# A change to a kernel

A Trainium2 kernel in Tile for eight cores. Each change is traced through the code before it is run; then its result is given, and at the end why.

## The reference

~~~python
import numpy as np
import jax
import jax.numpy as jnp
def _softmax(x, axis=-1):
    return jax.nn.softmax(x, axis=axis)
def _gelu(x):
    return jax.nn.gelu(x, approximate=True)
def _silu(x):
    return jax.nn.silu(x)
def _sigmoid(x):
    return jax.nn.sigmoid(x)
def _layernorm(x, axis=-1, eps=1e-05):
    m = jnp.mean(x, axis=axis, keepdims=True)
    v = jnp.var(x, axis=axis, keepdims=True)
    return (x - m) / jnp.sqrt(v + eps)
def _scatter_add(tgt, idx, src, axis=0):
    return tgt.at[idx].add(src)
def _segment_sum(src, seg, n):
    return jax.ops.segment_sum(src, seg, n)
kernel_name = 'mk_xattn_ffn_d1_seqx_r4_90878f'
def setup_float32(seed: int=0):
    np.random.seed(seed)
    _w = jnp.asarray
    def _rec_inputs():
        import jax
        import jax.numpy as jnp
        _rk = jax.random.key(0)
        x = -0.0002928 + 1 * jax.random.normal(jax.random.fold_in(_rk, 1), (32, 112, 256), jnp.float32)
        _lenS = 112 - jax.random.randint(jax.random.fold_in(_rk, 7), (32,), 0, max(1, 112 // 4) + 1, jnp.int32)
        _lenS2 = 375 - jax.random.randint(jax.random.fold_in(_rk, 8), (32,), 0, max(1, 375 // 4) + 1, jnp.int32)
        _ctx_768P = jax.random.normal(jax.random.fold_in(_rk, 11), (32, 16, 192), jnp.float32)
        _ctx_768c = jax.random.dirichlet(jax.random.fold_in(_rk, 511), 0.3 * jnp.ones((16,), jnp.float32), (32, 375))
        _ctx_768t = jnp.einsum('bsk,bkd->bsd', _ctx_768c, _ctx_768P)
        _ctx_768t = _ctx_768t * jax.lax.rsqrt(jnp.mean(jnp.square(_ctx_768t)) + 1e-12) * 0.953939
        ctx_768 = 2.09791e-05 + 1.00001 * (_ctx_768t + 0.3 * jax.random.normal(jax.random.fold_in(_rk, 611), (32, 375, 192), jnp.float32))
        return (x, ctx_768)
    x, ctx_768 = _rec_inputs()
    def _L0_xattn_setup():
        import jax, jax.numpy as jnp
        import numpy as np
        B, LQ, LKV = (2, 512, 512)
        C, CTX, H, DK = (256, 192, 16, 64)
        SCALE = DK ** (-0.5)
        key = jax.random.key(0)
        kx, ky, kq, kkv, kp, kb = jax.random.split(key, 6)
        return {'x': jax.random.normal(kx, (B, LQ, C), dtype=jnp.float32), 'y': jax.random.normal(ky, (B, LKV, CTX), dtype=jnp.float32), 'Wq': jax.random.normal(kq, (C, H * DK), dtype=jnp.float32) * C ** (-0.5), 'Wkv': jax.random.normal(kkv, (CTX, 2 * H * DK), dtype=jnp.float32) * CTX ** (-0.5), 'Wproj': jax.random.normal(kp, (H * DK, C), dtype=jnp.float32) * (H * DK) ** (-0.5), 'bproj': jax.random.normal(kb, (C,), dtype=jnp.float32) * 0.01}
    _L0_xattn_all = _L0_xattn_setup()
    _L0_xattn_in = {k: v for k, v in _L0_xattn_all.items() if k in ('Wq', 'Wkv', 'Wproj', 'bproj')}
    del _L0_xattn_all
    def _L0_ffn_setup():
        import jax, jax.numpy as jnp
        import numpy as np
        FF_DIM = 512
        TOP_K = 2
        key = jax.random.key(0)
        k1, k2, k3, k4 = jax.random.split(key, 4)
        B, S, D, E, F = (2, 512, 256, 8, FF_DIM)
        std = 0.006
        return {'x': jax.random.normal(k1, (B, S, D), dtype=jnp.float32), 'gate_w': jax.random.normal(k2, (D, E), dtype=jnp.float32) * 0.02, 'gate_up_w': jax.random.normal(k3, (E, D, 2 * F), dtype=jnp.float32) * std, 'down_w': jax.random.normal(k4, (E, F, D), dtype=jnp.float32) * std}
    _L0_ffn_all = _L0_ffn_setup()
    _L0_ffn_in = {k: v for k, v in _L0_ffn_all.items() if k in ('gate_w', 'gate_up_w', 'down_w')}
    del _L0_ffn_all
    return {'x': x, 'ctx_768': ctx_768, 'L0_xattn_Wq': _L0_xattn_in['Wq'], 'L0_xattn_Wkv': _L0_xattn_in['Wkv'], 'L0_xattn_Wproj': _L0_xattn_in['Wproj'], 'L0_xattn_bproj': _L0_xattn_in['bproj'], 'L0_ffn_gate_w': _L0_ffn_in['gate_w'], 'L0_ffn_gate_up_w': _L0_ffn_in['gate_up_w'], 'L0_ffn_down_w': _L0_ffn_in['down_w']}
def reference_float32(x, ctx_768, L0_xattn_Wq, L0_xattn_Wkv, L0_xattn_Wproj, L0_xattn_bproj, L0_ffn_gate_w, L0_ffn_gate_up_w, L0_ffn_down_w):
    import jax
    import jax.numpy as jnp
    def _L0_xattn_ref(x, y, Wq, Wkv, Wproj, bproj):
        import jax, jax.numpy as jnp
        import numpy as np
        B, LQ, LKV = (2, 512, 512)
        C, CTX, H, DK = (256, 192, 16, 64)
        SCALE = DK ** (-0.5)
        b, lq, _ = x.shape
        lkv = y.shape[1]
        q = (x @ Wq).reshape(b, lq, H, DK).transpose(0, 2, 1, 3)
        kv = (y @ Wkv).reshape(b, lkv, 2, H, DK).transpose(2, 0, 3, 1, 4)
        k, v = (kv[0], kv[1])
        atten = jax.nn.softmax(jnp.einsum('bhid,bhjd->bhij', q, k) * SCALE, axis=-1)
        res = jnp.einsum('bhij,bhjd->bhid', atten, v)
        res = res.transpose(0, 2, 1, 3).reshape(b, lq, H * DK)
        out = res @ Wproj + bproj
        return out
    def _L0_ffn_ref(x, gate_w, gate_up_w, down_w):
        import jax, jax.numpy as jnp
        import numpy as np
        FF_DIM = 512
        TOP_K = 2
        B, S, D = x.shape
        E = gate_up_w.shape[0]
        F = down_w.shape[1]
        x_flat = x.reshape(B * S, D)
        router_logits = x_flat @ gate_w
        router_probs = jax.nn.softmax(router_logits, axis=-1)
        top_k_probs, top_k_idx = jax.lax.top_k(router_probs, TOP_K)
        top_k_probs = top_k_probs / jnp.sum(top_k_probs, axis=-1, keepdims=True)
        gate_up = jnp.einsum('nd,edh->enh', x_flat, gate_up_w)
        gate_out = gate_up[..., :F]
        up_out = gate_up[..., F:]
        hidden = jax.nn.silu(gate_out) * up_out
        expert_out = jnp.einsum('enf,efd->end', hidden, down_w)
        out_t = jnp.transpose(expert_out, (1, 0, 2))
        sel = jnp.take_along_axis(out_t, top_k_idx[:, :, None], axis=1)
        output = jnp.sum(sel * top_k_probs[:, :, None], axis=1)
        return output.reshape(B, S, D)
    x = x + _L0_xattn_ref(_layernorm(x, axis=-1), ctx_768, L0_xattn_Wq, L0_xattn_Wkv, L0_xattn_Wproj, L0_xattn_bproj)
    x = x + _L0_ffn_ref(_layernorm(x, axis=-1), L0_ffn_gate_w, L0_ffn_gate_up_w, L0_ffn_down_w)
    return x
_drawn_inputs = setup_float32
def setup_float32(seed=0):
    import zlib
    import numpy as np
    out = dict(_drawn_inputs(seed))
    spreads = {}
    factors = {'L0_xattn_bproj': 6.152,
     'L0_ffn_gate_w': 8.0,
     'L0_ffn_gate_up_w': 8.0,
     'L0_ffn_down_w': 8.0}
    for name, (base, spread) in spreads.items():
        noise = np.random.default_rng([zlib.crc32(name.encode()), seed]).standard_normal(out[name].shape)
        drawn = base * np.exp(spread * noise) if base else spread * noise
        out[name] = jnp.asarray(drawn.astype(out[name].dtype))
    for name, factor in factors.items():
        out[name] = (out[name] * factor).astype(out[name].dtype)
    return out
def setup_inputs():
    return {k: jnp.asarray(v).astype(jnp.bfloat16) for k, v in setup_float32(0).items()}
def reference(**inputs):
    out = reference_float32(**{k: v.astype(jnp.float32) for k, v in inputs.items()})
    return jax.tree.map(lambda v: v.astype(jnp.bfloat16), out)
~~~

## The kernel

This version passes the check below. Lines that stand in the diff are not repeated here, as marked.

~~~python
import concourse.bass as bass
import concourse.tile as tile
from concourse import mybir
from concourse.dve_ops import TENSOR_MUL_SAT
from concourse.masks import make_identity, make_upper_triangular
F32 = mybir.dt.float32
BF = mybir.dt.bfloat16
ALU = mybir.AluOpType
ACT = mybir.ActivationFunctionType
AX = mybir.AxisListType
PSUM = bass.MemoryType.PSUM
EPS = 1e-5
ET = mybir.EngineType
I32 = mybir.dt.int32
F16 = mybir.dt.float16
U32 = mybir.dt.uint32
CAP = 224
BIG = 3.0e38
def input_shard_spec():
    ax = ("core_a", "core_b", "hbm")
    return {"x": (ax, None, None), "ctx_768": (ax, None, None)}
def kernel(tc, ins, outs):
    nc = tc.nc
    x, y = ins["x"], ins["ctx_768"]
    wq, wkv, wpr, bpr = (ins["L0_xattn_" + k] for k in ("Wq", "Wkv", "Wproj", "bproj"))
    wg, wgu, wd = (ins["L0_ffn_" + k] for k in ("gate_w", "gate_up_w", "down_w"))
    out = outs[0]
    NB, Q, D = 4, 112, 256
    T = NB * Q
    with (
        tc.sbuf_pool(name="const", bufs=1) as const,
        tc.sbuf_pool(name="small", bufs=4) as small,
    ):
      with (
        tc.sbuf_pool(name="attn", bufs=1) as attn,
# ... lines 36 to 41 stand in the diff
        yr = y[:, :, :].rearrange("b (p j) c -> p b (j c)", j=3)
        xr = x[:, :, :].rearrange("b q d -> q b d")
        wk_sb = attn.tile([128, 3, 1024], BF, name="wk_sb")
        wv_sb = attn.tile([128, 3, 1024], BF, name="wv_sb")
        wkr = wkv[:, 0:1024].rearrange("(s p) n -> p s n", p=64)
        wvr = wkv[:, 1024:2048].rearrange("(s p) n -> p s n", p=64)
        wq_sb = attn.tile([128, 2, 1024], BF, name="wq_sb")
        wpr_sb = attn.tile([128, 8, D], BF, name="wpr_sb")
        bpr_sb = attn.tile([Q, D], BF, name="bpr_sb")
        wg_sb = const.tile([128, 2, 8], BF, name="wg_sb")
        nc.sync.dma_start(out=y_sb[:, 0:2], in_=yr[:, 0:2])
        nc.scalar.dma_start(out=wk_sb[:64, :, :512], in_=wkr[:, :, :512])
        nc.sync.dma_start(out=wk_sb[64:, :, :512], in_=wkr[:, :, :512])
        nc.scalar.dma_start(out=x_sb[:], in_=xr)
        nc.sync.dma_start(out=wk_sb[:64, :, 512:], in_=wkr[:, :, 512:])
        nc.sync.dma_start(out=wk_sb[64:, :, 512:], in_=wkr[:, :, 512:])
        nc.scalar.dma_start(out=wq_sb[:], in_=wq[:, :].rearrange("(k p) n -> p k n", p=128))
        nc.sync.dma_start(out=wv_sb[:64], in_=wvr)
        nc.sync.dma_start(out=wv_sb[64:], in_=wvr)
        nc.sync.dma_start(out=y_sb[:, 2:4], in_=yr[:, 2:4])
        nc.sync.dma_start(out=bpr_sb[:], in_=bpr[:].unsqueeze(0).broadcast_to([Q, D]))
        nc.sync.dma_start(out=wpr_sb[:], in_=wpr[:, :].rearrange("(k p) n -> p k n", p=128))
        nc.sync.dma_start(out=wg_sb[:], in_=wg[:, :].rearrange("(k p) n -> p k n", p=128))
        wgu_sb, wd_sb = [], []
        for e in range(8):
            a = const.tile([128, 2, 1024], BF, name=f"wgu{e}")
            b = const.tile([128, 4, D], BF, name=f"wd{e}")
            nc.sync.dma_start(out=a[:], in_=wgu[e].rearrange("(k p) n -> p k n", p=128))
# ... lines 70 to 98 stand in the diff
        xT = attn.tile([128, 2, T], BF, name="xT")
        qT = attn.tile([128, 8, T], BF, name="qT")
# ... lines 101 to 116 stand in the diff
            tc.manual_schedule(engines={mybir.EngineType.PE}),
        ):
            def ty(p):
                for s in range(3):
                    ps = at.tile([128, 3, 128], BF, name="ps_at")
# ... lines 122 to 136 stand in the diff
                    for i in range(2):
                        r = slice(64 * i, 64 * i + 64)
                        nc.tensor.matmul(ps[:125, i, :], lhsT=yT[r, p, s, j * 125 : j * 125 + 125], rhs=wv_sb[r, s, hf * 512 : hf * 512 + 512], start=s == 0, stop=s == 2)
                for i, f in ((0, A), (1, V)):
                    f(vv[p][:, i, j, hf * 8 : hf * 8 + 8, :64], ps[:125, i, :].rearrange("p (h d) -> p h d", d=64))
            def s_unit(b, c):
                s = pair.tile([128, 2, 512], F32, name="ps_pair")
                for j in range(3):
                    for i in range(2):
                        r = slice(64 * i, 64 * i + 64)
                        nc.tensor.matmul(s[:, i, j * Q : j * Q + Q], lhsT=kT[b // 2][r, c, b % 2, j * 125 : j * 125 + 128], rhs=qT[r, c, b * Q : b * Q + Q], start=True, stop=True)
                p = pp.tile([125, 2, 336], BF, name="p")
                nc.scalar.activation(p[:], s[:125, :, :336], ACT.Exp, scale=0.125)
                return p[:].rearrange("p i n -> p (i n)")
            def pv_unit(b, g, ps2, o_sb):
                ob = at.tile([128, 4, 65], F32, name="ps_at")
                for cc in range(2):
                    for i in range(2):
                        h = 4 * g + 2 * cc + i
                        for j in range(3):
# ... lines 157 to 165 stand in the diff
                ps = at.tile([128, 8, Q], BF, name="ps_at")
                for c in range(8):
                    nc.tensor.transpose(ps[:, c, :], of[:, c * 128 : c * 128 + 128], ident[:Q, :Q])
                A(oT[b][:], ps[:])
            def post_p(b):
                pr = at.tile([128, D], F32, name="ps_at")
# ... lines 172 to 203 stand in the diff
                nc.scalar.activation(th[:], d12[:], ACT.Tanh, scale=0.5)
                nc.gpsimd.tensor_scalar(w12[:, b, 0:1], th[:], 0.5, 0.5, ALU.mult, ALU.add)
                nc.gpsimd.tensor_scalar(w12[:, b, 1:2], th[:], -0.5, 0.5, ALU.mult, ALU.add)
# ... lines 207 to 283 stand in the diff
                        for f in range(4):
                            nc.tensor.matmul(ps[:, d, :CAP].shape_from_register(rp_[e]), lhsT=wd_sb[e][:, f, d * 128 : d * 128 + 128], rhs=h[e][:, f, :CAP].shape_from_register(rp_[e]), start=f == 0, stop=f == 3)
                    ys = yss[e % 2]
# ... lines 287 to 302 stand in the diff
                        nc.tensor.transpose(pt_ps[:Q, st, t, :], pw[:, t, st * Q : st * Q + Q], ident[:Q, :Q])
                pt = pts[g]
                V(pt, pt_ps[:Q])
                down(7)
                yield
                y_ps = at.tile([128, 4, D], BF, name="ps_at")
                for st in range(4):
                    for d in range(2):
                        nc.tensor.transpose(y_ps[:Q, st, d * 128 : d * 128 + 128], yT[:, d, st * Q : st * Q + Q], ident[:])
                y2 = y2s[g]
                A(y2[:, 0:2], y_ps[:Q, 0:2])
                V(y2[:, 2:4], y_ps[:Q, 2:4])
                yield
                rs = late.tile([Q, 2, D], BF, name=f"res{g}")
                for t in range(2):
                    cps = at.tile([128, D], F32, name="ps_at")
                    for st in range(4):
                        nc.tensor.matmul(cps[:Q], lhsT=pt[:, st, t, :], rhs=y2[:, st, :], start=st == 0, stop=st == 3)
                    nc.vector.tensor_tensor(rs[:, t, :], cps[:Q], x1[:, b0 + t, :], ALU.add)
                res.append(rs)
            oT, xt2, res = {}, {}, []
# ... lines 324 to 358 stand in the diff
            v0 = [lambda j=j, hf=hf: v_unit(0, j, hf) for hf in range(2) for j in range(3)]
            v1 = [lambda j=j, hf=hf: v_unit(1, j, hf) for hf in range(2) for j in range(3)]
            def pv(b, g):
                if g == 0:
                    osb[b] = work.tile([Q, 16, 64], BF, name="o_sb")
                pv_unit(b, g, [P[b, 2 * g], P[b, 2 * g + 1]], osb[b])
            def phase(b, units, early):
                n = len(units)
                done = 0
                for c in range(8):
                    P[b, c] = s_unit(b, c)
                    while done < min(n, ((c + 1) * n + 7) // 8):
                        units[done]()
                        done += 1
                    for f in early.get(c, []):
                        f()
            L = lambda f, *a: lambda: f(*a)
            phase(0, v0 + k1[:3], {})
            phase(1, k1[3:], {1: [L(pv, 0, 0)], 3: [L(pv, 0, 1)], 5: [L(pv, 0, 2)], 7: [L(pv, 0, 3)]})
            phase(2, v1[:3], {1: [L(pv, 1, 0), L(post_t, 0)], 3: [L(pv, 1, 1), L(post_p, 0)], 5: [L(pv, 1, 2)], 6: [L(post_x, 0)], 7: [L(pv, 1, 3), L(post_r, 0)]})
            phase(3, v1[3:], {0: [L(post_t, 1)], 1: [L(pv, 2, 0), L(post_p, 1)], 3: [L(pv, 2, 1), L(post_x, 1)], 4: [L(post_r, 1)], 5: [L(pv, 2, 2)], 6: [], 7: [L(pv, 2, 3)]})
            r0 = route(0)
            post_t(2)
            pv(3, 0)
            post_p(2)
            pv(3, 1)
            G = moe(0, *r0)
            step = lambda n=1: [next(G, None) for _ in range(n)]
            step(1)
            pv(3, 2)
            step(1)
            pv(3, 3)
            post_x(2)
            step(1)
            post_t(3)
            post_r(2)
            step(1)
            post_p(3)
            step(5)
            post_x(3)
            step(1)
            post_r(3)
            step(4)
            r1 = route(1)
            step(20)
            for _ in moe(1, *r1):
                pass
        for g in range(2):
            every = evs[g]
            with tc.collective(replica_groups=[list(range(8))], shared_outs=[every], sems=1) as cc:
                (recv,) = cc.sems
                cc.remote_dma_broadcast_einops(every, res[g][:], remote_sem=recv, repeat="R p b f -> S p R b f")
                cc.wait_inc(recv, 16, acquire=[every])
            for b, eng in ((0, nc.sync), (1, nc.scalar)):
                eng.dma_start(out=out[:, :, :].rearrange("(r g b) q d -> g b q r d", r=8, g=2)[g, b], in_=every[:, :, b, :])
~~~

## The check

Each version is built for the chip and then run in the instruction-level simulator with its race detector on. The run must end, and the outputs must be finite and agree with the reference within bounds. A version can fail by a data race, a semaphore race, a deadlock, NaN or inf, wrong values, a read of memory that it has not written, or a refusal by the build. The simulator fills memory that was never written with NaN and refuses most reads of bytes that still belong to an earlier tile. Tile gives a tile its slot at its first write; tiles of one tag take their slots in the order in which the code first writes them, while other ready work may be reordered; a deadlock over slots is found when the kernel is built.

## Change 1, to the kernel above

~~~diff
--- before.py
+++ after.py
@@ -36,6 +36,7 @@
         tc.sbuf_pool(name="work", bufs=3) as work,
         tc.sbuf_pool(name="pp", bufs=17) as pp,
         tc.sbuf_pool(name="late", bufs=1) as late,
+        tc.sbuf_pool(name="mo", bufs=1) as mo,
       ):
         x_sb = attn.tile([Q, NB, D], BF, name="x_sb")
         y_sb = attn.tile([125, NB, 576], BF, name="y_sb")
@@ -70,29 +71,28 @@
             nc.sync.dma_start(out=b[:], in_=wd[e].rearrange("(k p) n -> p k n", p=128))
             wgu_sb.append(a)
             wd_sb.append(b)
+        tri = const.tile([Q, Q], BF, name="tri")
+        ones = const.tile([Q, Q], BF, name="ones")
+        iof = attn.tile([Q, 448], F32, name="iof")
+        io448 = const.tile([Q, 448], F16, name="io448")
+        io8 = const.tile([Q, 8], F32, name="io8")
+        warm = attn.tile([128, 512], BF, name="warm")
+        nc.vector.memset(warm[:], 0.0)
         ident = const.tile([128, 128], BF, name="ident")
         make_identity(nc, ident[:])
-        mhalf = const.tile([Q, 1], F32, name="mhalf")
+        mhalf = const.tile([Q, NB], F32, name="mhalf")
         nc.gpsimd.memset(mhalf[:], -0.5)
-        tri = const.tile([Q, Q], BF, name="tri")
-        make_upper_triangular(nc, tri[:], 1.0, diag=False)
-        ones = const.tile([Q, Q], BF, name="ones")
-        nc.gpsimd.memset(ones[:], 1.0)
-        iof = const.tile([Q, 448], F32, name="iof")
-        nc.gpsimd.iota(iof[:], pattern=[[1, 448]], base=0, channel_multiplier=0, allow_small_or_imprecise_dtypes=True)
-        io448 = const.tile([Q, 448], F16, name="io448")
-        nc.gpsimd.tensor_copy(io448[:], iof[:])
-        io1 = const.tile([Q, CAP], BF, name="io1")
-        nc.gpsimd.tensor_scalar_add(io1[:], iof[:, :CAP], 1.0)
         V, A = nc.vector.tensor_copy, nc.scalar.copy
+        def rstd(dst, var):
+            nc.gpsimd.tensor_scalar_add(dst, var, EPS)
+            nc.gpsimd.tensor_tensor(dst, dst, mhalf[:, : dst.shape[1]], ALU.pow)
         def layernorm(src, dst):
             st = small.tile([Q, 6], F32, name="st")
             nc.vector.bn_stats(out=st[:], in_=src)
             mv = small.tile([Q, 2], F32, name="mv")
             nc.vector.bn_aggr(out=mv[:], in_=st[:])
             rs = small.tile([Q, 1], F32, name="rs")
-            nc.gpsimd.tensor_scalar_add(mv[:, 1:2], mv[:, 1:2], EPS)
-            nc.gpsimd.tensor_tensor(rs[:], mv[:, 1:2], mhalf[:], ALU.pow)
+            rstd(rs[:], mv[:, 1:2])
             nc.vector.tensor_scalar(dst, src, mv[:, 0:1], rs[:], ALU.subtract, ALU.mult)
         yT = attn.tile([128, 2, 3, 375], BF, name="yT")
         xb = const.tile([Q, NB, D], F32, name="xb")
@@ -101,16 +101,14 @@
         kT = [attn.tile([128, 8, 2, 384], BF, name=f"kT{p}") for p in range(2)]
         vv = [attn.tile([125, 2, 3, 16, 65], BF, name=f"vv{p}") for p in range(2)]
         x1 = const.tile([Q, NB, D], F32, name="x1")
-        xnk = const.tile([128, NB, D], BF, name="xnk")
-        nc.gpsimd.memset(xnk[96:128], 0.0)
-        pd = const.tile([128, 2, 8, CAP], BF, name="pd")
-        nc.gpsimd.memset(pd[96:128], 0.0)
-        sc = const.tile([Q, NB, 16], BF, name="sc")
-        oh = const.tile([Q, NB, 2, 8], F32, name="oh")
+        xnk = const.tile([Q, NB, D], BF, name="xnk")
+        sc = const.tile([Q, NB, 2, 8], BF, name="sc")
+        rall = const.tile([Q, NB, 16], F32, name="rall")
+        oh = const.tile([Q, NB, 2, 2, 8], BF, name="oh")
         w12 = const.tile([Q, NB, 2], F32, name="w12")
         for p in range(2):
-            nc.gpsimd.memset(kT[p][:, :, :, 375:384], 0.0)
-            nc.gpsimd.memset(vv[p][:, :, :, :, 64:65], 1.0)
+            nc.vector.memset(kT[p][:, :, :, 375:384], 0.0)
+            nc.vector.memset(vv[p][:, :, :, :, 64:65], 1.0)
         with (
             tc.tile_pool(name="pair", bufs=3, space=PSUM) as pair,
             tc.tile_pool(name="at", bufs=2, space=PSUM) as at,
@@ -122,15 +120,18 @@
                     for j in range(3):
                         for i in range(2):
                             nc.tensor.transpose(ps[64 * i : 64 * i + 64, j, :125], y_sb[:, 2 * p + i, j * 192 + s * 64 : j * 192 + s * 64 + 64], ident[:125, :125])
-                    V(yT[:, p, s, :].rearrange("p (j n) -> p j n", j=3), ps[:, :, :125])
+                    (A if s == 1 else V)(yT[:, p, s, :].rearrange("p (j n) -> p j n", j=3), ps[:, :, :125])
             def k_unit(p, c):
                 ps = pair.tile([128, 2, 512], F32, name="ps_pair")
                 for s in range(3):
                     for i in range(2):
                         r = slice(64 * i, 64 * i + 64)
                         nc.tensor.matmul(ps[:, i, :375], lhsT=wk_sb[r, s, c * 128 : c * 128 + 128], rhs=yT[r, p, s, :], start=s == 0, stop=s == 2)
-                A(kT[p][:, c, 0, :375], ps[:, 0, :375])
-                V(kT[p][:, c, 1, :375], ps[:, 1, :375])
+                if p == 0:
+                    A(kT[p][:, c, 0, :375], ps[:, 0, :375])
+                    V(kT[p][:, c, 1, :375], ps[:, 1, :375])
+                else:
+                    V(kT[p][:, c, :, :375], ps[:, :, :375])
             def v_unit(p, j, hf):
                 ps = pair.tile([128, 2, 512], F32, name="ps_pair")
                 for s in range(3):
@@ -157,9 +158,9 @@
                             o0 = i * 336 + j * Q
                             m = min(128, 672 - o0)
                             nc.tensor.matmul(ob[:m, 2 * cc + i, :], lhsT=ps2[cc][:, o0 : o0 + m], rhs=vv[b // 2][:, b % 2, j, h, :], start=j == 0, stop=j == 2)
-                rl = small.tile([Q, 4, 1], F32, name="rl")
-                nc.vector.reciprocal(rl[:], ob[:Q, :, 64:65])
-                nc.vector.tensor_tensor(o_sb[:, 4 * g : 4 * g + 4, :], ob[:Q, :, :64], rl[:].broadcast_to([Q, 4, 64]), ALU.mult)
+                rl = rall[:, b, 4 * g : 4 * g + 4].unsqueeze(2)
+                nc.vector.reciprocal(rl, ob[:Q, :, 64:65])
+                nc.vector.tensor_tensor(o_sb[:, 4 * g : 4 * g + 4, :], ob[:Q, :, :64], rl.broadcast_to([Q, 4, 64]), ALU.mult)
             def post_t(b):
                 of = osb[b][:].rearrange("q h d -> q (h d)")
                 oT[b] = work.tile([128, 8, Q], BF, name="oT")
@@ -172,32 +173,26 @@
                 for c in range(8):
                     nc.tensor.matmul(pr[:Q], lhsT=oT[b][:, c, :], rhs=wpr_sb[:, c, :], start=c == 0, stop=c == 7)
                 nc.vector.tensor_tensor(x1[:, b, :], pr[:Q], xb[:, b, :], ALU.add)
-                layernorm(x1[:, b, :], xnk[:Q, b, :])
+                layernorm(x1[:, b, :], xnk[:, b, :])
             def post_x(b):
                 ps = at.tile([128, 2, Q], BF, name="ps_at")
                 for k in range(2):
-                    nc.tensor.transpose(ps[:, k, :], xnk[:Q, b, k * 128 : k * 128 + 128], ident[:Q, :Q])
+                    nc.tensor.transpose(ps[:, k, :], xnk[:, b, k * 128 : k * 128 + 128], ident[:Q, :Q])
                 xt2[b] = work.tile([128, 2, Q], BF, name="xt2")
                 V(xt2[b][:], ps[:])
             def post_r(b):
                 lg = at.tile([128, 8], F32, name="ps_at")
                 for k in range(2):
                     nc.tensor.matmul(lg[:Q], lhsT=xt2[b][:, k, :], rhs=wg_sb[:, k, :], start=k == 0, stop=k == 1)
-                ls = small.tile([Q, 8], F32, name="ls")
-                V(ls[:], lg[:Q])
                 m8 = small.tile([Q, 8], F32, name="m8")
-                nc.vector.max(m8[:], ls[:])
+                nc.vector.max(m8[:], lg[:Q])
                 ix = small.tile([Q, 8], U32, name="ix")
-                nc.vector.max_index(ix[:], m8[:], ls[:])
-                ixf = small.tile([Q, 2], F32, name="ixf")
-                V(ixf[:], ix[:, 0:2])
-                i8 = iof[:, 0:8]
-                gt = small.tile([Q, 8], F32, name="gt")
-                for k in range(2):
-                    nc.vector.tensor_scalar(oh[:, b, k, :], i8, ixf[:, k : k + 1], None, ALU.is_equal)
-                nc.vector.tensor_scalar(gt[:], i8, ixf[:, 0:1], None, ALU.is_gt)
-                nc.vector.tensor_tensor(sc[:, b, 0:8], oh[:, b, 0, :], oh[:, b, 1, :], ALU.add)
-                nc.vector.scalar_tensor_tensor(sc[:, b, 8:16], i8, ixf[:, 1:2], gt[:], ALU.is_gt, ALU.add)
+                nc.vector.max_index(ix[:], m8[:], lg[:Q])
+                ixb = ix[:, 0:2].unsqueeze(2).broadcast_to([Q, 2, 8])
+                i8 = io8[:].unsqueeze(1).broadcast_to([Q, 2, 8])
+                nc.vector.tensor_tensor(oh[:, b, 0], i8, ixb, ALU.is_equal)
+                nc.vector.tensor_tensor(oh[:, b, 1], i8, ixb, ALU.is_gt)
+                nc.vector.tensor_tensor(sc[:, b], oh[:, b, :, 0, :], oh[:, b, :, 1, :], ALU.add)
                 d12 = small.tile([Q, 1], F32, name="d12")
                 nc.vector.tensor_tensor(d12[:], m8[:, 0:1], m8[:, 1:2], ALU.subtract)
                 th = small.tile([Q, 1], F32, name="th")
@@ -207,77 +202,74 @@
             def route(g):
                 b0, b1 = 2 * g, 2 * g + 1
                 rp = at.tile([128, 3, 16], F32, name="ps_at")
-                mm = lambda o, l, r, st, sp_: nc.tensor.matmul(o, lhsT=l[:], rhs=r, start=st, stop=sp_)
-                sl, cu = slice(0, 8), slice(8, 16)
-                mm(rp[:Q, 2, :], ones, sc[:, b0, :], True, False)
-                mm(rp[:Q, 2, :], ones, sc[:, b1, :], False, True)
-                mm(rp[:Q, 0, sl], tri, sc[:, b0, sl], True, True)
-                mm(rp[:Q, 1, sl], tri, sc[:, b1, sl], True, False)
-                mm(rp[:Q, 1, sl], ones, sc[:, b0, sl], False, True)
-                mm(rp[:Q, 0, cu], tri, sc[:, b0, sl], True, False)
-                mm(rp[:Q, 0, cu], ones, sc[:, b0, cu], False, False)
-                mm(rp[:Q, 0, cu], ones, sc[:, b1, cu], False, True)
-                mm(rp[:Q, 1, cu], tri, sc[:, b1, sl], True, False)
-                mm(rp[:Q, 1, cu], ones, sc[:, b0, sl], False, False)
-                mm(rp[:Q, 1, cu], ones, sc[:, b0, cu], False, False)
-                mm(rp[:Q, 1, cu], ones, sc[:, b1, cu], False, True)
+                f16 = lambda b: sc[:, b].rearrange("q a e -> q (a e)")
+                def mm(o, *ops):
+                    for i, (l, r) in enumerate(ops):
+                        nc.tensor.matmul(o, lhsT=l[:], rhs=r, start=i == 0, stop=i == len(ops) - 1)
+                mm(rp[:Q, 0, 8:16], (tri, sc[:, b0, 0]), (ones, sc[:, b0, 1]), (ones, sc[:, b1, 1]))
+                mm(rp[:Q, 1, 8:16], (tri, sc[:, b1, 0]), (ones, sc[:, b0, 0]), (ones, sc[:, b0, 1]), (ones, sc[:, b1, 1]))
+                mm(rp[:Q, 2, :], (ones, f16(b0)), (ones, f16(b1)))
+                po = small.tile([Q, 2, 2, 8], F32, name="po")
+                for k in range(2):
+                    nc.vector.tensor_tensor(po[:, :, k, :], rp[:Q, 0:2, 8:16], oh[:, b0 : b0 + 2, 0, k, :], ALU.mult)
+                ps = small.tile([Q, 2, 2], F32, name="pos")
+                nc.vector.tensor_reduce(ps[:], po[:], AX.X, ALU.add)
+                pw, pu = pws[g], pus[g]
+                for t in range(2):
+                    pa, pb = pabs[t]
+                    for k, p in ((0, pa), (1, pb)):
+                        nc.vector.tensor_scalar(p, io448[:], ps[:, t, k : k + 1], None, ALU.is_equal)
+                    nc.vector.tensor_tensor(pu[:, t, :], pa, pb, ALU.add)
                 cn = small.tile([1, 16], I32, name="cn")
                 nc.vector.tensor_scalar_max(cn[:, 0:8], rp[0:1, 2, 0:8], 1.0)
                 V(cn[:, 8:16], rp[0:1, 2, 8:16])
-                rk = small.tile([Q, 2, 8], F32, name="rk")
-                nc.vector.scalar_tensor_tensor(rk[:], rp[:Q, 0:2, 0:8], 1.0, sc[:, b0 : b0 + 2, 0:8], ALU.add, ALU.mult)
-                po = small.tile([Q, 2, 2, 8], F32, name="po")
-                for k in range(2):
-                    nc.vector.tensor_tensor(po[:, :, k, :], rp[:Q, 0:2, 8:16], oh[:, b0 : b0 + 2, k, :], ALU.mult)
-                ps = small.tile([Q, 2, 2], F32, name="pos")
-                nc.vector.tensor_reduce(ps[:], po[:], AX.X, ALU.add)
-                for e in range(8):
-                    for t in range(2):
-                        nc.vector.tensor_scalar(pd[:Q, t, e, :], io1[:], rk[:, t, e : e + 1], None, ALU.is_equal)
-                pw = pws[g]
                 for t in range(2):
                     pa, pb = pabs[t]
-                    for k, p in ((0, pa), (1, pb)):
-                        nc.vector.tensor_scalar(p, io448[:], ps[:, t, k : k + 1], w12[:, b0 + t, k : k + 1], ALU.is_equal, ALU.mult)
-                    nc.vector.tensor_tensor(pw[:, t, :], pa, pb, ALU.add)
-                return cn, pw
-            def moe(g, cn, pw):
+                    nc.gpsimd.tensor_scalar(pa, pa, w12[:, b0 + t, 0:1], None, ALU.mult)
+                    nc.gpsimd.tensor_scalar(pb, pb, w12[:, b0 + t, 1:2], None, ALU.mult)
+                    nc.gpsimd.tensor_tensor(pw[:, t, :], pa, pb, ALU.add)
+                return cn, pw, pu
+            def moe(g, cn, pw, pu):
                 b0 = 2 * g
+                _, off = nc.values_load_multi_w_load_instructions(cn[0:1, 8:16], engines=[ET.Pool, ET.DVE], min_val=0, max_val=448, skip_runtime_bounds_check_because="counts of the tokens of one group")
                 _, nn = nc.values_load_multi_w_load_instructions(cn[0:1, 0:8], engines=[ET.PE, ET.Activation, ET.DVE], min_val=1, max_val=CAP, skip_runtime_bounds_check_because="counts of the tokens of one group")
-                _, off = nc.values_load_multi_w_load_instructions(cn[0:1, 8:16], engines=[ET.Pool, ET.DVE], min_val=0, max_val=448, skip_runtime_bounds_check_because="counts of the tokens of one group")
-                rp_, ra, rv = [], [], []
+                rp_, ra, rv, ra4, rv4 = [], [], [], [], []
                 for e in range(8):
                     i = 8 * g + e
                     rp_.append(nc.tensor.shape_register(i))
                     ra.append(nc.scalar.shape_register(i))
-                    rv.append(nc.vector.shape_register(i))
+                    ra4.append(nc.scalar.shape_register(16 + i))
+                    rv4.append(nc.vector.shape_register(i))
                 xg, h = {}, {}
-                yT = yTs[g]
+                yT, xp = yTs[g], xps[g]
+                dp = pair.tile([128, 2, 512], F32, name="ps_pair")
+                for d in range(2):
+                    for t in range(2):
+                        nc.tensor.matmul(dp[:, d, :448], lhsT=xnk[:, b0 + t, d * 128 : d * 128 + 128], rhs=pu[:, t, :], start=t == 0, stop=t == 1)
+                V(xp[:, 0, :448], dp[:, 0, :448])
+                A(xp[:, 1, :448], dp[:, 1, :448])
                 def disp(e):
                     n = nn[e]
                     nc.tensor.move_shape([rp_[e]], [[(1, n)]])
-                    nc.vector.move_shape([rv[e]], [[(1, n), (256, 2)]])
+                    nc.vector.move_shape([rv4[e]], [[(1, n), (256, 4)]])
                     nc.scalar.move_shape([ra[e]], [[(1, n), (256, 2)]])
-                    ps = at.tile([128, 2, 256], F32, name="ps_at")
-                    for d in range(2):
-                        for t in range(2):
-                            nc.tensor.matmul(ps[:, d, :CAP].shape_from_register(rp_[e]), lhsT=xnk[:, b0 + t, d * 128 : d * 128 + 128], rhs=pd[:, t, e, :].shape_from_register(rp_[e]), start=t == 0, stop=t == 1)
-                    xg[e] = xgs[e % 2]
-                    nc.vector.tensor_copy(xg[e][:, :, :CAP].shape_from_register(rv[e]), ps[:, :, :CAP].shape_from_register(rv[e]))
-                def gu(e, hf):
-                    if hf == 0:
+                    nc.scalar.move_shape([ra4[e]], [[(1, n), (256, 4)]])
+                    xg[e] = xgs[e % 3]
+                    V(xg[e][:, :, :CAP], xp[:, :, bass.ds(off[e], CAP)])
+                def gu(e, a):
+                    if a == 0:
                         h[e] = hs[e % 2]
                     ps = pair.tile([128, 2, 512], F32, name="ps_pair")
-                    pv4 = ps[:].rearrange("p a (f n) -> p a f n", f=2)
-                    for a in range(2):
-                        for fi in range(2):
-                            f = 2 * hf + fi
-                            for k in range(2):
-                                c0 = a * 512 + f * 128
-                                nc.tensor.matmul(pv4[:, a, fi, :CAP].shape_from_register(rp_[e]), lhsT=wgu_sb[e][:, k, c0 : c0 + 128], rhs=xg[e][:, k, :CAP].shape_from_register(rp_[e]), start=k == 0, stop=k == 1)
-                    sg = sgs[(2 * e + hf) % 3]
-                    nc.scalar.activation(sg[:, :, :CAP].shape_from_register(ra[e]), pv4[:, 0, :, :CAP].shape_from_register(ra[e]), ACT.Silu)
-                    nc.vector.custom_op(TENSOR_MUL_SAT, out=h[e][:, 2 * hf : 2 * hf + 2, :CAP].shape_from_register(rv[e]), in0=pv4[:, 1, :, :CAP].shape_from_register(rv[e]), in1=sg[:, :, :CAP].shape_from_register(rv[e]), s0=BIG, s1=-BIG)
+                    pv4 = ps[:].rearrange("p a (f n) -> p (a f) n", f=2)
+                    for f in range(4):
+                        for k in range(2):
+                            c0 = a * 512 + f * 128
+                            nc.tensor.matmul(pv4[:, f, :CAP].shape_from_register(rp_[e]), lhsT=wgu_sb[e][:, k, c0 : c0 + 128], rhs=xg[e][:, k, :CAP].shape_from_register(rp_[e]), start=k == 0, stop=k == 1)
+                    sg = sgs[e % 2]
+                    if a == 0:
+                        nc.scalar.activation(sg[:, :, :CAP].shape_from_register(ra4[e]), pv4[:, :, :CAP].shape_from_register(ra4[e]), ACT.Silu)
+                    else:
+                        nc.vector.custom_op(TENSOR_MUL_SAT, out=h[e][:, :, :CAP].shape_from_register(rv4[e]), in0=pv4[:, :, :CAP].shape_from_register(rv4[e]), in1=sg[:, :, :CAP].shape_from_register(rv4[e]), s0=BIG, s1=-BIG)
                 def down(e):
                     ps = at.tile([128, 2, 256], F32, name="ps_at")
                     for d in range(2):
@@ -287,16 +279,17 @@
                     nc.scalar.activation(ys[:, :, :CAP].shape_from_register(ra[e]), ps[:, :, :CAP].shape_from_register(ra[e]), ACT.Copy)
                     (nc.vector if e == 7 else nc.gpsimd).tensor_copy(yT[:, :, bass.ds(off[e], CAP)], ys[:, :, :CAP])
                 disp(0)
+                disp(1)
                 yield
                 for e in range(8):
-                    if e < 7:
-                        disp(e + 1)
+                    if e < 6:
+                        disp(e + 2)
                     gu(e, 0)
+                    gu(e, 1)
                     yield
-                    gu(e, 1)
                     if e > 0:
                         down(e - 1)
-                    yield
+                        yield
                 pt_ps = at.tile([128, 4, 2, Q], BF, name="ps_at")
                 for t in range(2):
                     for st in range(4):
@@ -324,35 +317,61 @@
             k0 = kT[0][:].rearrange("p c i n -> p (c i n)")
             v0f = vv[0][:Q].rearrange("p a b c d -> p (a b c d)")
             hs = [k0[:, 1024 * i : 1024 * i + 1024].rearrange("p (f n) -> p f n", n=256) for i in range(2)]
-            xgs = [k0[:, 2048 + 512 * i : 2560 + 512 * i].rearrange("p (f n) -> p f n", n=256) for i in range(2)]
-            sgs = [k0[:, 3072 + 512 * i : 3584 + 512 * i].rearrange("p (f n) -> p f n", n=256) for i in range(3)]
-            yTs = [k0[:, 4608:5952].rearrange("p (d n) -> p d n", d=2), wq_sb[:].rearrange("p k n -> p (k n)")[:, :1344].rearrange("p (d n) -> p d n", d=2)]
+            sgs = [k0[:, 2048 + 1024 * i : 3072 + 1024 * i].rearrange("p (f n) -> p f n", n=256) for i in range(2)]
+            wkf = wk_sb[:].rearrange("p s n -> p (s n)")
+            xgs = [wkf[:, 512 * i : 512 * i + 512].rearrange("p (f n) -> p f n", n=256) for i in range(3)]
+            xps = [wkf[:, 1536:2880].rearrange("p (d n) -> p d n", d=2)] * 2
+            yTs = [k0[:, 4096:5440].rearrange("p (d n) -> p d n", d=2), wq_sb[:].rearrange("p k n -> p (k n)")[:, :1344].rearrange("p (d n) -> p d n", d=2)]
             yss = [yT[:].rearrange("p a b n -> p (a b n)")[:, 512 * i : 512 * i + 512].rearrange("p (f n) -> p f n", n=256) for i in range(2)]
             pts = [v0f[:, 896 * i : 896 * i + 896].rearrange("p (s t q) -> p s t q", t=2, q=Q) for i in range(2)]
             pws = [v0f[:, 1792 + 896 * i : 2688 + 896 * i].rearrange("p (t n) -> p t n", t=2) for i in range(2)]
             y2s = [v0f[:, 3584 + 1024 * i : 4608 + 1024 * i].rearrange("p (s d) -> p s d", d=D) for i in range(2)]
-            wkf = wk_sb[:Q].rearrange("p s n -> p (s n)")
-            pabs = [[wkf[:, 448 * (2 * t + k) : 448 * (2 * t + k) + 448] for k in range(2)] for t in range(2)]
+            pus = [y_sb[:Q].rearrange("p b n -> p (b n)")[:, 896 * i : 896 * i + 896].rearrange("p (t n) -> p t n", t=2) for i in range(2)]
+            pabs = [[mo.tile([Q, 448], BF, name=f"pab{t}{k}")[:] for k in range(2)] for t in range(2)]
             evs = [kT[1][:Q].rearrange("p c i n -> p (c i n)"), vv[1][:Q].rearrange("p a b c d -> p (a b c d)")]
             evs = [v[:, :4096].rearrange("p (r b f) -> p r b f", r=8, b=2) for v in evs]
+            def const_setup():
+                make_upper_triangular(nc, tri[:], 1.0, diag=False)
+                nc.gpsimd.memset(ones[:], 1.0)
+                nc.gpsimd.iota(iof[:], pattern=[[1, 448]], base=0, channel_multiplier=0, allow_small_or_imprecise_dtypes=True)
+                nc.gpsimd.tensor_copy(io448[:], iof[:])
+                nc.gpsimd.tensor_copy(io8[:], iof[:, 0:8])
+            wps = at.tile([128, 512], F32, name="ps_at")
+            for _ in range(9):
+                nc.tensor.matmul(wps[:], lhsT=warm[:, :128], rhs=warm[:], start=True, stop=True)
             ty(0)
+            st4 = attn.tile([Q, NB, 6], F32, name="st4")
+            mv4 = attn.tile([Q, NB, 2], F32, name="mv4")
+            rs4 = attn.tile([Q, NB], F32, name="rs4")
+            xn4 = attn.tile([Q, NB, D], BF, name="xn4")
             for b in range(NB):
-                xn = work.tile([Q, D], BF, name="xn")
-                layernorm(x_sb[:, b, :], xn[:])
-                ps = at.tile([128, 2, Q], BF, name="ps_at")
+                nc.vector.bn_stats(out=st4[:, b, :], in_=x_sb[:, b, :])
+            for b in range(NB):
+                nc.vector.bn_aggr(out=mv4[:, b, :], in_=st4[:, b, :])
+            rstd(rs4[:], mv4[:, :, 1])
+            for b in range(NB):
+                nc.vector.tensor_scalar(xn4[:, b, :], x_sb[:, b, :], mv4[:, b, 0:1], rs4[:, b : b + 1], ALU.subtract, ALU.mult)
+            for c in range(6):
+                k_unit(0, c)
+            ps = at.tile([128, 2, NB, Q], BF, name="ps_at")
+            for b in range(NB):
                 for k in range(2):
-                    nc.tensor.transpose(ps[:, k, :], xn[:, k * 128 : k * 128 + 128], ident[:Q, :Q])
-                V(xT[:, :, b * Q : b * Q + Q], ps[:])
-                nc.gpsimd.tensor_tensor(xb[:, b, :], x_sb[:, b, :], bpr_sb[:], ALU.add)
-            for c in range(8):
+                    nc.tensor.transpose(ps[:, k, b, :], xn4[:, b, k * 128 : k * 128 + 128], ident[:Q, :Q])
+            for k, f in ((0, V), (1, A)):
+                f(xT[:, k, :], ps[:, k].rearrange("p b q -> p (b q)"))
+            for c in range(6, 8):
                 k_unit(0, c)
             for c in range(0, 8, 2):
                 ps = pair.tile([128, 2, 512], F32, name="ps_pair")
                 for i in range(2):
                     for k in range(2):
                         nc.tensor.matmul(ps[:, i, :T], lhsT=wq_sb[:, k, (c + i) * 128 : (c + i) * 128 + 128], rhs=xT[:, k, :], start=k == 0, stop=k == 1)
-                (A if c % 4 else V)(qT[:, c : c + 2, :], ps[:, :, :T])
+                for i, f in ((0, A), (1, V)):
+                    f(qT[:, c + i, :], ps[:, i, :T])
             ty(1)
+            for b in range(NB):
+                nc.gpsimd.tensor_tensor(xb[:, b, :], x_sb[:, b, :], bpr_sb[:], ALU.add)
+            const_setup()
             P = {}
             osb = {}
             k1 = [lambda c=c: k_unit(1, c) for c in range(8)]
~~~

### Trace

1. Hunks in order.
   - A pool `mo` is added.
   - Constant setup moves. `iof` goes to `attn`; `io8`, `warm` and a wider `mhalf` are new; `pd` and `io1` go; `rstd` is factored out.
   - `xnk` shrinks to 112 partitions. `sc` and `oh` get new shapes, and `rall` replaces `rl`. The kT and vv memsets move to DVE.
   - `ty` and `k_unit` change which engine evacuates PSUM.
   - `post_r` reads `lg` in PSUM directly and compares against uint32 indices.
   - `route` drops the rank columns and builds `pu`.
   - `moe` dispatches all tokens once through `dp` into `xp`, then slices by `off[e]`. Shape registers 16 to 31 appear. `gu` takes gate or up whole.
   - Overlays on kT[0], wk_sb and y_sb are rearranged. The prologue gains warm-up matmuls, a batched layernorm and `const_setup`.

2. Space. Gone per partition: `pd` 7168 B, `io1` 448 B, three `xn` slots of 512 B and several small tags. Added: `mo` 4 x 896 = 3584 B, `xn4` 2048 B, `warm` 1024 B and a few hundred bytes. SBUF use falls. PSUM stays at 3 x 2 + 2 = 8 banks.

3. Constants: who writes before the first read? `mhalf` is memset to [Q,4], and `mhalf[:, : dst.shape[1]]` takes 4 columns for `rs4` and 1 for `rs`. `tri`, `ones`, `io448` and `io8` are written in `const_setup()`, called before any `phase`; `post_r(0)` first runs in phase 2. `xb` is now written after `ty(1)`, ahead of `post_p`. Each has its writer earlier in the trace, and Tile supplies the waits.

4. Prologue slots. The `ps_at` order is `wps`, three tiles of `ty(0)`, then `ps` [128,2,4,112] bf16 = 1792 B, inside one bank. `wps` has no reader; it is released after its nine matmuls. PE runs `k_unit(0, 0..5)` between, and these take only `ps_pair`. The transposes wait for `xn4`, which depends on DVE, Pool and the x DMA, none of which waits on those transposes. No cycle forms.

5. Do V on `ps[:, 0]` and A on `ps[:, 1]` of that one-bank tile collide? The Trainium skill on PSUM says two engines in one bank and quadrant raise PSUM_COLLISION even when both read. Tile serializes same-bank accesses of two engines within one tensor, so they are ordered. In `k_unit`, in the qT copies and in `dp` the two halves lie in different banks.

6. `post_r`. `nc.vector.max` and `max_index` take `lg[:Q]` with `m8` in SBUF, so one PSUM input each. Then `i8` is float32 [Q,2,8] and `ixb` is uint32 broadcast to [Q,2,8]. Is the mix legal? The Trainium skill says DVE computes in fp32 and converts integer operands, exactly below 2^24, and a comparison is not a bit-vector operation. Indices are 0 to 7. Whether the builder insists on equal input dtypes is not stated; nothing printed indicates a refusal. `sc[:, b, 0]` is eq0+eq1 and `sc[:, b, 1]` is gt0+gt1, the same numbers as the former columns 0:8 and 8:16, exact in bf16.

7. `route`. The group for `rp[:Q, 0, 8:16]` is tri·eq(b0) + ones·gt(b0) + ones·gt(b1): prior tokens plus the expert's offset. For t=1, ones·eq(b0) is added. Row 2 holds counts and offsets. Each group stops before the next starts in that bank, so a start clears only bits of finished groups. `rp[:, 0:2, 0:8]` is now unwritten; is it read? `po` reads `8:16` and `cn` reads row 2 only, so no.

8. Placement. `pa` is `io448 == pos` without weight, `pu = pa + pb`, then Pool scales `pa` and `pb` in place and forms `pw`. The Pool write comes after DVE's read in the trace, a WAR that Tile tracks. `pos` is at most 447, exact in fp16. For g=1 the same `mo` tiles are rewritten after Pool's reads, again tracked.

9. Dispatch. `dp[:, d, :448]` contracts 112 partitions: `xnk[:, b0 + t, ...]` [112,128] with `pu[:, t, :]` [112,448]. That is 1792 B in each bank, with start at t=0 and stop at t=1. The former zero padding of partitions 96:128 is needless, since no operand reaches past 112.

10. `xp[:, :, bass.ds(off[e], CAP)]`: `off` can reach 448, plus 224 = 672, exactly the width from `wkf[:, 1536:2880]` (1344 = 2 x 672). Columns 448:672 are not written by V or A. Are they unwritten memory? They are bytes of `wk_sb`, filled in all 3072 columns and 128 partitions by the four wk DMAs: finite weights in the same tile. An expert with zero count uses n=1 and computes a harmless finite column that no pick addresses as its own; later writes or zero placement cover it.

11. Overlays. In wk_sb, `xgs` covers 0:1536 and `xp` 1536:2880. In kT[0] (6144 columns), `hs` is 0:2048, `sgs` 2048:4096 and `yTs[0]` 4096:5440. In y_sb (2304 columns), `pus` is 0:1792. All are disjoint. Last earlier readers: wk in `k_unit(1, 7)` of phase 1, kT[0] in phase 1, y_sb in `ty(1)`. `route(0)` follows phase 3.

12. Expert loop. e=0: `disp(0)`, `disp(1)` before the loop, then `disp(2)` fills xgs[2]. e=1: `disp(3)` rewrites xgs[0] after `gu(0)`. e=5: `disp(7)` uses xgs[1], last read by `gu(4)`. e=6 and e=7 dispatch nothing. `hs[e % 2]` is rewritten by `gu(e+1)` after `down(e-1)`. Register pattern `(1, n), (256, 4)` suits sg, h and the view `"p a (f n) -> p (a f) n"`, whose four blocks step 256. c0 = a*512 + f*128 gives gate for a=0, up for a=1. The two-bank PSUM read matches the Trainium skill's errata page, which allows several banks in one instruction.

13. Registers. `off` is loaded for Pool and DVE, and DVE now uses it in every `disp`; `ra4` uses indices 16 to 31. The Trainium skill does not say how many shape registers exist; no printed line rejects 31.

14. Generator. Yields are 1 + 8 + 7 + 2 = 18; the steps before `route(1)` sum to 14, and `step(20)` ends G before `moe(1)` rewrites `xp`. No `ps_at` or `ps_pair` tile stays open across a yield.

15. Weighing. No data race, slot cycle or unwritten read follows from the lines. The riskiest new access is the slice of `xp` past column 448, closed by the wk DMAs and by the n-limited matmuls. Remaining doubt is the mixed-dtype compare and the register indices at build. The forecast is a pass.

Verdict before the run: it passes the check (chance of passing: 79 in 100).

### Result

The version passed the check.

## Why change 1 passed

A near version gave wrong values:

~~~text
AssertionError: relative error 6.035425e-02 > 2e-2
assert 0.06035425442739007 < 0.02
~~~

From that version to this one:

~~~diff
--- before.py
+++ after.py
@@ -332,5 +332,4 @@
             evs = [v[:, :4096].rearrange("p (r b f) -> p r b f", r=8, b=2) for v in evs]
             def const_setup():
-                nc.vector.memset(xps[0][:, :, 448:], 0.0)
                 make_upper_triangular(nc, tri[:], 1.0, diag=False)
                 nc.gpsimd.memset(ones[:], 1.0)
~~~

The place that could most easily break is the tail of `xp`. `xp[:, :, bass.ds(off[e], CAP)]` can reach column 448 + 224 = 672, but V and A fill only `:448`. `xps` is `wkf[:, 1536:2880]`, so the tail holds the finite K weights that the wk DMAs loaded. `disp` copies it, but `xg[e][:, k, :CAP].shape_from_register(rp_[e])` multiplies only n columns.

The near version zeroed that tail in `const_setup()`, which is called after `ty(1)`, before phases 0 and 1 run `k_unit(1, c)`. Those units still read `wk_sb`. The two tails are flat columns 1984:2208 and 2656:2880. In `wk_sb` these are s=1 columns 960:1024 and s=2 columns 0:160 and 608:832, on all 128 partitions, so parts of c = 0, 1, 4, 5, 6 and 7 became zero.

K for batches 2 and 3 was therefore wrong but finite, which fits `relative error 6.035425e-02`. Tile kept the memset in program order between the two readers, so no race arose. The rule comes from the code: an overlay may be written only after the last reader of the bytes under it. The first overlay writes that remain, in `route(0)` and `moe(0, *r0)`, follow phase 3.

The trace in hindsight. The forecast was right. Step 10 decided it, with step 11's last reader of wk, `k_unit(1, 7)` in phase 1.

One step is false. Step 12 says "`hs[e % 2]` is rewritten by `gu(e+1)`". `gu(e+1)` writes `hs[(e+1) % 2]`; `hs[e % 2]` is next rewritten by `gu(e+2)`, after `down(e)` in iteration e+1, so the conclusion stands.

The pass settles step 6's mixed float32 and uint32 compare and step 13's indices up to 31, for the build and the simulator; a chip run is not run. Step 13 rested on no printed limit.

To carry over. When a tile's bytes are reused through a view, place every write to the view, a clearing memset included, after the last reader of the original tile in program order; Tile's ordering then preserves a misplaced write as wrong values, not as a race.
